# A change to a kernel

A Trainium2 kernel in raw Bass. Each change is traced through the code before it is run; then its result is given, and at the end why.

## The inputs

From the reference program:

~~~python
kernel_name = 'mk_conv_preact_d2_conv_nchw256_r2_c597e8'
~~~

The reference program's inputs, by name, type and shape:

~~~text
x: float32 [4, 128, 112, 112]
L0_conv_ln_gamma: float32 [128]
L0_conv_ln_beta: float32 [128]
L0_conv_w_qkv: float32 [384, 128]
L0_conv_b_qkv: float32 [384]
L0_conv_w_out: float32 [128, 128]
L0_conv_b_out: float32 [128]
L1_conv_Wqkv: float32 [128, 384]
L1_conv_bqkv: float32 [384]
L1_conv_dw_w: float32 [128, 1, 3, 3]
L1_conv_dw_b: float32 [128]
L1_conv_Wproj: float32 [128, 128]
L1_conv_bproj: float32 [128]
L1_conv_bn1_g: float32 [128]
L1_conv_bn1_b: float32 [128]
L1_conv_bn1_m: float32 [128]
L1_conv_bn1_v: float32 [128]
L1_conv_alpha1: float32 [1]
L1_conv_Wfc1: float32 [128, 1024]
L1_conv_bfc1: float32 [1024]
L1_conv_Wfc2: float32 [1024, 128]
L1_conv_bfc2: float32 [128]
L1_conv_bn2_g: float32 [128]
L1_conv_bn2_b: float32 [128]
L1_conv_bn2_m: float32 [128]
L1_conv_bn2_v: float32 [128]
L1_conv_alpha2: float32 [1]
~~~

## The kernel

This version passes the check below. Parts that the changes do not touch are left out, as marked.

~~~python
from contextlib import ExitStack
import numpy as np
import concourse.bass as bass
from concourse import mybir
F32 = mybir.dt.float32
BF16 = mybir.dt.bfloat16
F32R = mybir.dt.float32r
ALU = mybir.AluOpType
ACT = mybir.ActivationFunctionType
AX = mybir.AxisListType
P = 128
NIMG, C, H, W = 4, 128, 112, 112
# ... lines 13 to 15 left out
STRIPS = H // STRIP_ROWS
STRIP = STRIP_ROWS * W
GROUP_PAIRS = (4, 3)
GROUP_FIRST = (0, 4)
GROUPS = 2 * STRIPS
NG = NIMG * GROUPS
QUADS = 4
VCOLS = 2 * (HD + 1)
BLOCK_ROWS = 4
# ... lines 25 to 30 left out
GN_STRIP = 12
# ... lines 32 to 43 left out
GN_EPS, LN_EPS, BN_EPS = 1e-5, 1e-5, 1e-5
# ... lines 45 to 48 left out
CMATS = ["ident", "gmat", "cmask", "bias_lk", "bias_lv"]
def build(nc, x_d, vec_d, fc1b_d, dw_d, wm_d, cm_d, w1_d, w2_d, sel_d, out_d):
    with ExitStack() as ctx:
# ... lines 52 to 55 left out
        x1_d = nc.dram_tensor("x1", (NIMG, C, HW), F32, kind="Internal").ap()
# ... lines 57 to 66 left out
        pws = [sb(f"pw_{n}", [P, 2, P], F32R) for n in ("hi", "lo")]
        ctxs = [sb(f"ctx_{n}", [P, NIMG, P], F32R) for n in ("hi", "lo")]
        ident16 = sb("ident16", [P, P], BF16)
# ... lines 70 to 73 left out
        mv = sb("mv", [P, 2, 2])
        gmv = sb("gmv", [P, 2, 2])
        gdev = sb("gdev", [P, 2])
        gvar = sb("gvar", [P, 2])
        gc = sb("gc", [P, 2, NIMG, 2])
        ctxm = sb("ctxm", [P, P])
        gpar = sb("gpar", [P, NIMG, 2])
        def v(name, n=1):
            k = VEC.index(name)
            return vec[:, k:k + n]
        def wmat(name):
            return wm[:, WMATS.index(name), :]
        def cmat(name):
            return cm[:, CMATS.index(name), :]
# ... lines 88 to 104 left out
        qs = sb("qs", [P, 2, 8, 64], F32, stack_b)
        mx = sb("mx", [P, 2, P], BF16, stack_b)
        xg = sb("xg", [P, 2, 512], F32, stack_b)
# ... lines 108 to 113 left out
        xns = [sb(f"xn_{n}", [P, 2, 512], F32R, stack_b) for n in ("hi", "lo")]
        kx = sb("kx", [P, 2, 8, 2, 64], F32, stack_b)
        q16 = sb("q16", [P, 2, 8, 64], BF16, stack_b)
        k16 = sb("k16", [P, 2, 8, 2, 64], BF16, stack_b)
        mt16 = sb("mt16", [P, 2, P], BF16, stack_b)
        prob = sb("prob", [P, QUADS, 8, 64], F32, stack_b)
        rden = sb("rden", [P, 2, 4, 8], F32, stack_b)
        oh = sb("oh", [P, 2, 512], F32, stack_b)
        ot = sb("ot", [P, 2, 512], F32, stack_b)
# ... lines 123 to 144 left out
        bank = [ctx.enter_context(nc.psum_tensor(f"bank{n}", [P, 512], F32)) for n in range(8)]
# ... lines 146 to 148 left out
        xb_loaded = sem("xb_loaded")
# ... lines 150 to 170 left out
        gvar_ready = sem("gvar_ready")
        grs_ready = sem("grs_ready")
        gcoef_ready = sem("gcoef_ready")
        xg_ready = sem("xg_ready")
# ... lines 175 to 184 left out
        q_ready = sem("q_ready")
        k_mm = sem("k_mm")
        k_ready = sem("k_ready")
        v_mm = sem("v_mm")
        v_ready = sem("v_ready")
        q16_ready = sem("q16_ready")
# ... lines 191 to 193 left out
        mt_mm = sem("mt_mm")
        mt_ready = sem("mt_ready")
        st_mm = sem("st_mm")
        prob_ready = sem("prob_ready")
        pv_mm = sem("pv_mm")
        rden_ready = sem("rden_ready")
        oh_ready = [sem(f"oh_ready{n}") for n in range(2)]
        ot_mm = sem("ot_mm")
        ot_ready = sem("ot_ready")
        out_mm = sem("out_mm")
        ob_ready = sem("ob_ready")
        x1_ready = sem("x1_ready")
# ... lines 206 to 243 left out
        def windows(s, gg):
            w0, n = 2 * GROUP_FIRST[gg], 2 * GROUP_PAIRS[gg]
            a = ximg[:, bass.ds(s * STRIP, STRIP)]
            return a.rearrange("p (r w c) -> p w r c", r=WIN, w=W // WIN)[:, w0:w0 + n]
        def by_window(t, gg):
            n = 2 * GROUP_PAIRS[gg]
            return t[:, 0:64 * n].rearrange("p (w r c) -> p w r c", r=WIN, c=WIN)
# ... lines 251 to 254 left out
                    def near(k, g=(i * STRIPS + s) * 2 + gg if isinstance(s, int) else None):
                        return g is None or 0 <= g + k < NG
# ... lines 257 to 264 left out
        def strip_after(i, s, k):
            return (i + 1, s + k - STRIPS) if isinstance(s, int) and s + k >= STRIPS else (i, s + k)
        def strip_back(i, s):
            return (i - 1, STRIPS - 1) if isinstance(s, int) and s == 0 else (i, s - 1)
        def norms_at(i):
            return ((0, i + 1),) * (i + 1 < NIMG) + ((1, i - 1),) * (i > 0)
        def at_norms(i, s):
            return isinstance(s, int) and s == GN_STRIP
# ... lines 273 to 275 left out
                    def near(k, b=i * BLOCKS + h * 4 + u if isinstance(h, int) else None):
                        return b is None or 0 <= b + k < NB
# ... lines 278 to 292 left out
        def value_blocks(gg):
            n = GROUP_PAIRS[gg]
            for w2 in range(2):
                for s in range(2):
                    src = bank[7][64 * w2:64 * w2 + 64, 0:P * n]\
                        .rearrange("p (t j s d) -> p t j s d", j=QUADS, s=2, d=HD)[:, :, :, s, :]
                    yield vx[64 * s:64 * s + 64, gg, w2:2 * n:2, :, (HD + 1) * s:(HD + 1) * s + HD], src
        def hold(eng):
            eng.sem_inc(waits_passed, 1)
        block = ctx.enter_context(nc.Block())
        @block.sync
        def _(sp):
            for dst, src in ((vec, vec_d), (fc1b, fc1b_d), (dw, dw_d), (wm, wm_d), (cm, cm_d)):
                sp.dma_start(dst[:], src).then_inc(consts_loaded, 16)
# ... lines 307 to 317 left out
            def swap_strip(i, s):
                S = i * STRIPS + s
                sp.wait_ge(x1_summed, S + 1)
                hold(sp)
# ... lines 322 to 324 left out
                hold(sp)
                if not (isinstance(s, int) and S == 0):
                    sp.wait_ge(xb_loaded, S * 16)
                hold(sp)
                src = x_d[i + 1] if i + 1 < NIMG else x1_d[0]
                sp.dma_start(ximg[:, bass.ds(s * STRIP, STRIP)],
                             src[:, bass.ds(s * STRIP, STRIP)]).then_inc(xb_loaded, 16)
            load_xs(0, 0)
            for i in range(NIMG):
# ... lines 334 to 340 left out
                with sp.Fori(1, STRIPS - GN_LEAD) as s:
                    if more:
                        sp.wait_ge(xs_done, s + (i * STRIPS + GN_LEAD))
                        hold(sp)
# ... lines 345 to 352 left out
            def load_next(i, h, sp_, base):
                s = h * 2 + sp_
                if not (isinstance(h, int) and base + h == 0):
                    sp.wait_ge(xl_loaded[sp_], (base + h) * 16)
                hold(sp)
                src = x1_d[i + 1] if i + 1 < NIMG else x1_d[0]
                sp.dma_start(ximg[:, bass.ds(s * STRIP, STRIP)],
                             src[:, bass.ds(s * STRIP, STRIP)]).then_inc(xl_loaded[sp_], 16)
            def freed_c(i, h):
                for sp_ in range(2):
                    sp.wait_ge(tfull_ready, h * 2 + (i * STRIPS + sp_ + 1))
                    hold(sp)
# ... lines 365 to 369 left out
            def store(i, b, bb, B):
                sp.wait_ge(y_ready, B + 1)
                hold(sp)
# ... lines 373 to 383 left out
        def _(pool):
# ... lines 385 to 387 left out
            g.memset(mx[:], 0.0).then_inc(ones_set, 1)
# ... lines 389 to 392 left out
            def gn_coef(n, kinds):
                pool.wait_ge(gvar_ready, n + 1)
                hold(pool)
                for k, image in kinds:
                    m = g.tensor_tensor(gc[:, k, image, 0:1], gvar[:, k:k + 1], neghalf[:, 0:1], ALU.pow)
                m.then_inc(grs_ready, 1)
                pool.wait_ge(grs_ready, n + 1)
                for k, image in kinds:
                    m = g.tensor_scalar(gc[:, k, image, 1:2], gmv[:, k, 0:1], -1.0, gc[:, k, image, 0:1],
                                        ALU.mult, ALU.mult)
                m.then_inc(gcoef_ready, 1)
            def ln_rstd(G, gg):
                n = GROUP_PAIRS[gg]
                pool.wait_ge(lnmv_ready, G + 1)
                hold(pool)
# ... lines 408 to 411 left out
            def xn_low(G, gg):
                n = P * GROUP_PAIRS[gg]
                pool.wait_ge(xn_ready, G + 1)
                g.tensor_tensor(xns[1][:, gg, 0:n], xn[:, gg, 0:n], xns[0][:, gg, 0:n].bitcast(F32),
                                ALU.subtract).then_inc(xnl_ready, 1)
            def cast_k(G, gg):
                n = GROUP_PAIRS[gg]
# ... lines 419 to 430 stand in the diff
                xw = windows(s, gg)
# ... lines 432 to 449 stand in the diff
            g.memset(oring[:], 0.0).then_inc(oring_clear, 1)
            def low_strips(h0, h1):
                with pool.Fori(h0, h1) as h:
                    for sp in range(2):
# ... lines 454 to 459 left out
            def residual_d(B, b, bb):
                pool.wait_ge(wb_ready, B + 1)
                hold(pool)
                g.tensor_tensor(xw[:, bb, :], wb[:, bb, :], ximg[:, bass.ds(b * BLOCK, BLOCK)],
                                ALU.add).then_inc(xw_ready, 1)
            def step_d(Q, B, u, near, at):
                i, b = at(0)
                if isinstance(b, int) and b == BLOCKS - 4:
                    pool.wait_ge(tap_ready, (B + 1) * NTAP)
                    hold(pool)
# ... lines 470 to 480 left out
        def _(act):
            a = nc.scalar
            act.wait_ge(consts_loaded, 16 * NCONST)
            a.activation(pws[0][:], wm[:, 0:2, :], ACT.Copy)
            a.activation(lws[0][:], wm[:, WMATS.index("lwq"):WMATS.index("lwq") + 4, :], ACT.Copy)\
                .then_inc(weights_hi, 1)
            act.wait_ge(par_ready, 1)
            def late_high():
                act.wait_ge(late_loaded, 32)
                a.activation(w1s[0][:], w1f[:], ACT.Copy)
# ... lines 491 to 496 stand in the diff
                a.activation(xn[:, gg, 0:n], bank[5][:, 0:n], ACT.Identity, bias=v("beta"),
                             scale=v("gamma"))
                a.activation(xns[0][:, gg, 0:n], bank[5][:, 0:n], ACT.Identity, bias=v("beta"),
                             scale=v("gamma")).then_inc(xn_ready, 1)
# ... lines 501 to 507 stand in the diff
                act.wait_ge(k_mm, G + 1)
                kp = bank[4][:, 0:n].rearrange("p (w k) -> p w k", k=64)
                a.activation(kx[:, gg, 0:n // 64, 0, :], kp, ACT.Identity, bias=par_("bk_lo"),
# ... lines 511 to 521 stand in the diff
                for j in range(QUADS):
                    m = a.activation(prob[:, j, 0:n // 64].rearrange("p w q -> p (w q)"), bank[j][:, 0:n], ACT.Exp)
                m.then_inc(prob_ready, 1)
# ... lines 525 to 563 stand in the diff
                a.activation(tsth[:, sp, :], tfull[:, sp, :], ACT.Copy).then_inc(tsth_ready, 1)
            def strip_c(S):
                for cc, (_, n) in enumerate(KV_CHUNKS):
                    K = S * len(KV_CHUNKS) + cc
# ... lines 568 to 579 left out
            def tb_high(B, bb):
                act.wait_ge(tf_ready, B + 1)
                a.activation(tbh[:, bb, :], tf[:, bb, :], ACT.Copy).then_inc(tbh_ready, 1)
            def q_high(B, bb, prev=True, n=4):
# ... lines 584 to 586 left out
                a.activation(qf[:], bank[n][:, 0:BLOCK], ACT.Relu, bias=v("blq"))
                a.activation(qh[:, bb, :], bank[n][:, 0:BLOCK], ACT.Relu, bias=v("blq"))\
                    .then_inc(qh_ready, 1)
            def o_read(B, u, prev=True, after=True, n=4):
                act.wait_ge(o_mm, B + 1)
                rows = bank[n][:, 0:BLOCK].rearrange("p (r c) -> p r c", c=W)
                for ring, row in ring_copies(u, prev, after):
                    a.activation(oring[:, ring, 1:W + 1], rows[:, row, :], ACT.Copy)
                a.activation(oring[:, ring_rows(u), 1:W + 1], rows, ACT.Copy).then_inc(o_ready, 1)
            def dw_high(B):
                act.wait_ge(tap_ready, (B + 1) * NTAP)
                a.activation(dwh[:], bank[5][:, 0:BLOCK], ACT.Copy).then_inc(dwh_ready, 1)
            def scaled_x(i, b, bb):
                a.activation(ub[:, bb, :], ximg[:, bass.ds(b * BLOCK, BLOCK)], ACT.Identity,
                             bias=gpar[:, i, 1:2], scale=gpar[:, i, 0:1]).then_inc(u_ready, 1)
            def t1_high(B, bb):
                act.wait_ge(t1_ready, B + 1)
                a.activation(t1h[:, bb, :], t1[:, bb, :], ACT.Copy).then_inc(t1h_ready, 1)
                a.activation(wb[:, bb, :], t1[:, bb, :], ACT.Identity, bias=par_("K2"),
                             scale=par_("s2")).then_inc(wb_ready, 1)
            def hidden(B, j):
                H = B * NF + j
                act.wait_ge(h_mm, H + 1)
                if j not in SPLIT_J:
                    a.activation(hw[:, WHOLE_J.index(j), :], bank[j % FC1_BANKS][:, 0:BLOCK], ACT.Gelu,
                                 bias=fc1b[:, j:j + 1]).then_inc(hf_ready, 1)
# ... lines 613 to 616 left out
                a.activation(hf[:, k % 2, :], bank[j % FC1_BANKS][:, 0:BLOCK], ACT.Gelu,
                             bias=fc1b[:, j:j + 1]).then_inc(hf_ready, 1)
                act.wait_ge(hf_ready, H + 1)
                a.activation(hh[:, k, :], hf[:, k % 2, :], ACT.Copy).then_inc(hh_ready, 1)
            def step_d(Q, B, u, near, at):
# ... lines 622 to 632 left out
                if near(4):
                    b = at(4)[1]
                    o_read(B + 4, u, prev=not (isinstance(b, int) and b == 0),
                           after=not (isinstance(b, int) and b == BLOCKS - 1))
# ... lines 637 to 654 left out
        def _(dve):
            d = nc.vector
            dve.wait_ge(consts_loaded, 16 * NCONST)
            d.tensor_copy(ident16[:], cmat("ident"))
            dve.wait_ge(ones_set, 3)
            d.tensor_copy(sel16[:].rearrange("p a b -> p (a b)"), sel_f[:]).then_inc(consts_cast, 1)
            d.tensor_scalar(par_("bq_s"), v("bq"), float(HD) ** -0.5, None, ALU.mult)
            d.tensor_tensor(par_("bk_lo"), v("bk"), v("mask_lo"), ALU.mult)
            d.tensor_tensor(par_("bk_hi"), v("bk"), v("mask_hi"), ALU.mult)
            d.tensor_scalar(par_("s1"), v("v1"), BN_EPS, None, ALU.add).then_inc(par_sq, 1)
            d.tensor_scalar(par_("s2"), v("v2"), BN_EPS, None, ALU.add).then_inc(par_sq, 1)
# ... lines 666 to 670 left out
            d.tensor_tensor(par_("r1"), par_("r1"), v("g1"), ALU.mult)
            d.tensor_tensor(par_("r2"), par_("r2"), v("g2"), ALU.mult).then_inc(par_chain, 1)
            dve.wait_ge(par_chain, 3)
            d.tensor_tensor(par_("B1"), v("m1"), par_("r1"), ALU.mult)
            d.tensor_tensor(par_("B2"), v("m2"), par_("r2"), ALU.mult)
            d.tensor_tensor(par_("s1"), par_("r1"), v("a1"), ALU.add)
            d.tensor_tensor(par_("s2"), par_("r2"), v("a2"), ALU.add).then_inc(par_chain, 1)
# ... lines 678 to 681 left out
            d.tensor_tensor(par_("cb"), bank[7][:, 0:1], v("bproj"), ALU.add).then_inc(par_chain, 1)
            dve.wait_ge(par_chain, 5)
            d.scalar_tensor_tensor(par_("K1"), par_("cb"), par_("s1"), par_("B1"), ALU.mult, ALU.add)
            d.scalar_tensor_tensor(par_("K2"), v("bfc2"), par_("s2"), par_("B2"), ALU.mult, ALU.add)\
                .then_inc(par_ready, 1)
            dve.wait_ge(weights_hi, 1)
            d.tensor_tensor(pws[1][:], wm[:, 0:2, :], pws[0][:].bitcast(F32), ALU.subtract)
# ... lines 689 to 691 left out
            def late_low():
                dve.wait_ge(late_hi, 1)
                d.tensor_tensor(w1s[1][:], w1f[:], w1s[0][:].bitcast(F32), ALU.subtract)
                for k, j in enumerate(SPLIT_J):
                    m = d.tensor_tensor(w2s[1][:, k, :], w2[:, j, :], w2s[0][:, k, :].bitcast(F32), ALU.subtract)
                m.then_inc(late_lo, 1)
            def norm_moments(kinds):
                for k, image in kinds:
                    if k == 1:
                        dve.wait_ge(x1_summed, (image + 1) * STRIPS)
                    elif image == 0:
                        dve.wait_ge(gst_ready, 1)
                    else:
# ... lines 705 to 730 stand in the diff
                for t in range(n):
                    m = d.bn_stats(lnst[:, gg, t, :], bank[5][:, P * t:P * t + P])
                m.then_inc(lnst_ready, 1)
            def ln_moments(G, gg):
                n = GROUP_PAIRS[gg]
                dve.wait_ge(lnst_ready, G + 1)
                hold(dve)
                for t in range(n):
                    m = d.bn_aggr(lnmv[:, gg, t, :], lnst[:, gg, t, :])
                m.then_inc(lnmv_ready, 1)
            def ln_norm(G, gg):
                n = GROUP_PAIRS[gg]
                dve.wait_ge(lnrs_ready, G + 1)
                for t in range(n):
                    m = d.tensor_scalar(xc[:, gg, P * t:P * t + P], bank[5][:, P * t:P * t + P],
                                        lnmv[:, gg, t, 0:1], lnrs[:, gg, t:t + 1], ALU.subtract, ALU.mult)
                m.then_inc(xc_ready, 1)
            def v_evac(G, gg):
                dve.wait_ge(v_mm, G + 1)
# ... lines 750 to 759 stand in the diff
                for j in range(QUADS):
                    m = d.tensor_reduce(mx[:, gg, 32 * j:32 * j + 2 * n],
                                        bank[j][:, 0:P * n].rearrange("p (e k) -> p e k", k=64), AX.X, ALU.max)
# ... lines 763 to 775 stand in the diff
            def bn_halves(dst, src):
                for h in range(2):
                    m = d.bn_stats(dst(h), src[:, h * BLOCK:(h + 1) * BLOCK])
                return m
            def next_stats(i, n):
                dve.wait_ge(xs_loaded, (i * STRIPS + n + 1) * 16)
                hold(dve)
                bn_halves(lambda h: gst1[:, bass.ds(n * 2 + h, 1), :].rearrange("p a c -> p (a c)"), xs)\
                    .then_inc(xs_done, 1)
            def strip_stats(i, s, done):
                dve.wait_ge(x1_ready, done)
                hold(dve)
# ... lines 788 to 803 stand in the diff
                if norms:
# ... lines 805 to 846 stand in the diff
            m.then_inc(gst_ready, 1)
# ... lines 848 to 856 stand in the diff
                if i == 0:
                    dve.wait_ge(xb_loaded, ((NIMG - 1) * STRIPS + s + 1) * 16)
                else:
                    dve.wait_ge(xl_loaded[sp], ((i - 1) * (STRIPS // 2) + h + 1) * 16)
                hold(dve)
                if not (i == 0 and isinstance(h, int) and h == 0):
                    dve.wait_ge(tstl_ready, i * STRIPS + s - 1)
                d.tensor_scalar(tfull[:, sp, :], ximg[:, bass.ds(s * STRIP, STRIP)], gc[:, 1, i, 0:1],
                                gc[:, 1, i, 1:2], ALU.mult, ALU.add).then_inc(tfull_ready, 1)
            def strip_c(S):
                for cc, (_, n) in enumerate(KV_CHUNKS):
                    dve.wait_ge(kv_mm, S * len(KV_CHUNKS) + cc + 1)
                    src = bank[2 + cc][:, 0:2 * P * n].rearrange("p (t c) -> p t c", c=2 * P)
                    bias = cm[:, CMATS.index("bias_lk"):CMATS.index("bias_lk") + 2, :]\
                        .rearrange("p (a b) c -> p a (b c)", a=1).to_broadcast([P, n, 2 * P])
                    d.tensor_tensor(kv[:, cc, 0:n].rearrange("p t b c -> p t (b c)"), src, bias,
                                    ALU.add).then_inc(kv_ready, 1)
            def context_masked(i):
# ... lines 875 to 877 left out
                d.tensor_tensor(ctxm[:], bank[6 + i % 2][:, 0:P], cmat("cmask"), ALU.mult).then_inc(ctxm_ready, 1)
# ... lines 879 to 883 left out
            dve.wait_ge(gcoef_ready, NIMG + 1)
            norm_strip(0, 0, 0)
            norm_strip(0, 0, 1)
            for i in range(NIMG):
                def pair(h):
                    for sp in range(2):
                        strip_c(i * STRIPS + h * 2 + sp)
                        if i == 0 and isinstance(h, int) and h == 0 and sp == 0:
                            strip_stats(NIMG - 1, STRIPS - 1, NG)
                        if not (isinstance(h, int) and h == STRIPS // 2 - 1):
                            norm_strip(i, h + 1, sp)
                        elif i + 1 < NIMG:
                            if i + 1 == NIMG - 1 and sp == 0:
                                dve.wait_ge(gcoef_ready, NIMG + 2)
                            norm_strip(i + 1, 0, sp)
                pair(0)
                with dve.Fori(1, STRIPS // 2 - 1) as h:
                    pair(h)
# ... lines 902 to 909 stand in the diff
                if u % 2 == 0:
                    dve.wait_ge(xl_loaded[u % 4 // 2], ((NIMG - 1) * QUADS_D + Q + u // 4 + 1) * 16)
                    hold(dve)
                d.tensor_scalar(tf[:, bb, :], ximg[:, bass.ds(b * BLOCK, BLOCK)], gc[:, 1, image, 0:1],
                                gc[:, 1, image, 1:2], ALU.mult, ALU.add).then_inc(tf_ready, 1)
# ... lines 915 to 922 left out
            def taps(B, u, k0, k1, image, last=False, first=False):
                acc = bank[5][:, 0:BLOCK].rearrange("p (r c) -> p r c", c=W)
                for k in range(k0, k1):
                    dy, dx = TAPS[k]
                    if k == 0:
# ... lines 928 to 930 left out
                        if last:
                            dve.wait_ge(pad_ready, image + 1)
                    else:
                        dve.wait_ge(tap_ready, B * NTAP + k)
                    src = oring[:, BLOCK_ROWS * u + dy:BLOCK_ROWS * (u + 1) + dy, dx:dx + W]
                    if k == 0:
                        m = d.tensor_scalar(acc, src, dw[:, k:k + 1], None, ALU.mult)
                    else:
                        m = d.scalar_tensor_tensor(acc, src, dw[:, k:k + 1], acc, ALU.mult, ALU.add)
# ... lines 940 to 944 left out
            def mix(B, bb):
                dve.wait_ge(u_ready, B + 1)
                dve.wait_ge(proj_mm, B + 1)
                d.scalar_tensor_tensor(t1[:, bb, :], bank[4][:, 0:BLOCK], par_("s1"), ub[:, bb, :],
                                       ALU.mult, ALU.add).then_inc(t1_ready, 1)
# ... lines 950 to 953 left out
            def finish(B, S, bb, reuse):
                if reuse:
# ... lines 956 to 958 left out
                d.scalar_tensor_tensor(yb[:, bb, :], bank[6 + bb][:, 0:BLOCK], par_("s2"), xw[:, bb, :],
                                       ALU.mult, ALU.add).then_inc(y_ready, 1)
            def step_d(Q, B, u, near, at):
# ... lines 962 to 967 left out
                def taps_ahead(k0, k1):
                    if near(2):
                        image, b = at(2)
                        taps(B + 2, (u + 2) % 4, k0, k1, image, isinstance(b, int) and b == BLOCKS - 1)
# ... lines 972 to 983 left out
            d.tensor_scalar(gpar[:, :, 0], gc[:, 1, :, 0], par_("s1"), None, ALU.mult)
            d.tensor_scalar(gpar[:, :, 1], gc[:, 1, :, 1], par_("s1"), par_("K1"), ALU.mult, ALU.add)\
# ... lines 986 to 1009 left out
        def _(pe):
            mm = nc.tensor.matmul
            tr = nc.tensor.transpose
            pe.wait_ge(consts_loaded, 16 * NCONST)
# ... lines 1014 to 1028 stand in the diff
                for t in range(GROUP_PAIRS[gg]):
                    m = tr(bank[5][:, P * t:P * t + P], xg[:, gg, P * t:P * t + P], cmat("ident"))
                m.then_inc(xt_mm, 1)
            def ln_back(G, gg):
                pe.wait_ge(xc_ready, G + 1)
                for t in range(GROUP_PAIRS[gg]):
                    m = tr(bank[5][:, P * t:P * t + P], xc[:, gg, P * t:P * t + P], cmat("ident"))
                m.then_inc(xnt_mm, 1)
            def split_mm(out, w, x, start=True, stop=True):
                mm(out, w[0], x[0], start=start, stop=False)
                mm(out, w[1], x[0], start=False, stop=False)
                return mm(out, w[0], x[1], start=False, stop=stop)
            def project_k(G, gg):
                n = P * GROUP_PAIRS[gg]
                split_mm(bank[4][:, 0:n], [w[:, 1, :] for w in pws], [x[:, gg, 0:n] for x in xns])\
# ... lines 1044 to 1050 stand in the diff
                    c = slice(P * t, P * t + P)
                    m = mm(bank[7][:, c], xn[:, gg, c], wmat("wv"), start=True, stop=True)
                m.then_inc(v_mm, 1)
            def quad_rows(j):
                return slice(32 * j, 32 * j + 32)
            def score_rows(G, gg, reuse):
                pe.wait_ge(q16_ready, G + 1)
                pe.wait_ge(k16_ready, G + 1)
                if reuse:
                    pe.wait_ge(prob_ready, G)
                for w in range(2 * GROUP_PAIRS[gg]):
                    t, w2 = w // 2, w % 2
                    for j in range(QUADS):
                        m = mm(bank[j][64 * w2:64 * w2 + 64, P * t:P * t + P], q16[quad_rows(j), gg, w, :],
                               k16[quad_rows(j), gg, w, :, :].rearrange("p s k -> p (s k)"), start=True, stop=True)
# ... lines 1066 to 1072 stand in the diff
                    for j in range(QUADS):
                        mm(bank[j][:, P * t:P * t + P], sel16[quad_rows(j), t, :], mt16[quad_rows(j), gg, :],
                           start=(t == 0), stop=True, skip_group_check=True)
                for w in range(2 * GROUP_PAIRS[gg]):
                    for j in range(QUADS):
                        m = mm(bank[j][:, 64 * w:64 * w + 64],
                               kx[quad_rows(j), gg, w, :, :].rearrange("p s k -> p (s k)"),
                               qs[quad_rows(j), gg, w, :], start=False, stop=True, skip_group_check=True)
                m.then_inc(st_mm, 1)
            def attend(G, gg, h):
                for t in range(2 * h, min(2 * h + 2, GROUP_PAIRS[gg])):
                    for j in range(QUADS):
                        for w2 in range(2):
                            c = (t % 2) * QUADS * VCOLS + j * VCOLS
                            m = mm(bank[6 + h][64 * w2:64 * w2 + 64, c:c + VCOLS],
                                   prob[:, j, 2 * t + w2, :], vx[:, gg, 2 * t + w2, j, :], start=True, stop=True)
                m.then_inc(pv_mm, 1)
            def out_transpose(G, gg):
# ... lines 1091 to 1097 stand in the diff
                pe.wait_ge(ot_ready, G + 1)
                mm(bank[4][:, 0:n], wmat("wout"), ot[:, gg, 0:n], start=True, stop=True).then_inc(out_mm, 1)
            def prologue():
                ln_transpose(0, 0)
                ln_back(0, 0)
# ... lines 1103 to 1162 stand in the diff
                t0, n = KV_CHUNKS[cc]
                for t in range(n):
                    c = slice(P * (t0 + t), P * (t0 + t) + P)
                    for k, (x, w) in enumerate(((tsth, lws[0]), (tsth, lws[1]), (tstl, lws[0]))):
                        if cc == 0 and t == 0 and k == 2:
                            pe.wait_ge(tstl_ready, S + 1)
                        m = mm(bank[2 + cc][:, 2 * P * t:2 * P * t + 2 * P], x[:, sp, c],
                               w[:, 1:3, :].rearrange("p a b -> p (a b)"), start=(k == 0), stop=(k == 2))
                m.then_inc(kv_mm, 1)
            def context(i, K, cc, first=False, last=False):
                n = KV_CHUNKS[cc][1]
                pe.wait_ge(krel_ready, K + 1)
                for t in range(n):
                    m = mm(bank[6 + i % 2][:, 0:P], krel[:, cc, t, :], kv[:, cc, t, 1, :],
                           start=(first and t == 0), stop=(last and t == n - 1), skip_group_check=True)
                m.then_inc(ctx_mm, 1)
            def strip_c(i, s, sp):
                S = i * STRIPS + s
                start = isinstance(s, int) and s == 0
# ... lines 1182 to 1193 left out
            pe.wait_ge(ob_ready, NG)
            for i in range(NIMG):
                strip_c(i, 0, 0)
                strip_c(i, 1, 1)
                with pe.Fori(1, STRIPS // 2) as h:
# ... lines 1199 to 1206 stand in the diff
            def lq(B, bb, n=4):
                pe.wait_ge(tbh_ready, B + 1)
                pe.wait_ge(tbl_ready, B + 1)
                split_mm(bank[n][:, 0:BLOCK], [w[:, 0, :] for w in lws],
                         [tbh[:, bb, :], tbl[:, bb, :]]).then_inc(lq_mm, 1)
            def attention_out(B, image, bb, n=4):
                pe.wait_ge(ql_ready, B + 1)
                split_mm(bank[n][:, 0:BLOCK], [c[:, image, :] for c in ctxs], [qh[:, bb, :], ql[:, bb, :]])\
                    .then_inc(o_mm, 1)
            def project(B):
                pe.wait_ge(dwl_ready, B + 1)
                split_mm(bank[4][:, 0:BLOCK], [w[:, 3, :] for w in lws], [dwh[:], dwl[:]])\
                    .then_inc(proj_mm, 1)
            def fc1(B, bb, j):
# ... lines 1221 to 1225 left out
                split_mm(out, [x[:, P * j:P * j + P] for x in w1s], [t1h[:, bb, :], t1l[:, bb, :]])\
                    .then_inc(h_mm, 1)
            def fc2(B, bb, j):
                out = bank[6 + bb][:, 0:BLOCK]
                first, last = j == 0, j == NF - 1
                if j in SPLIT_J:
                    k = SPLIT_J.index(j)
                    pe.wait_ge(hl_ready, B * NS + k + 1)
                    m = split_mm(out, [w[:, k, :] for w in w2s], [hh[:, k, :], hl[:, k, :]],
                                 start=first, stop=last)
                else:
                    pe.wait_ge(hf_ready, B * NF + j + 1)
                    m = mm(out, w2[:, j, :], hw[:, WHOLE_J.index(j), :], start=first, stop=last)
# ... lines 1239 to 1271 left out
def _constants():
    eye = np.eye(P, dtype=np.float32)
    grp = np.arange(P) // (C // 32)
    gmat = (grp[:, None] == grp[None, :]).astype(np.float32) * np.float32(0.25)
# ... lines 1276 to 1281 left out
    return eye, gmat, cmask, sel, mask_lo, np.float32(1) - mask_lo
def kernel(**inputs):
# ... lines 1284 to 1286 left out
    eye, gmat, cmask, sel, mask_lo, mask_hi = _constants()
# ... lines 1288 to 1290 left out
    col = {
# ... lines 1292 to 1298 left out
        "bv": bqkv[2 * C:][o], "blq": lb[0:C],
# ... lines 1300 to 1306 left out
    cmats = {
        "ident": eye, "gmat": gmat, "cmask": cmask,
# ... lines 1309 to 1329 left out
~~~

## The check

Each version is built for the chip and then run in the instruction-level simulator with its race detector on. The run must end, and the outputs must be finite and agree with the reference within bounds. A version can fail by a data race, a semaphore race, a deadlock, NaN or inf, wrong values, a read of memory that it has not written, or a refusal by the build. The simulator fills memory that was never written with NaN and refuses most reads of bytes that still belong to an earlier tile.

## Change 1, to the kernel above

~~~diff
--- before.py
+++ after.py
@@ -419,12 +419,17 @@
                 pool.wait_ge(k_ready, G + 1)
                 hold(pool)
                 g.tensor_copy(k16[:, gg, 0:2 * n], kx[:, gg, 0:2 * n]).then_inc(k16_ready, 1)
+            def cast_q(G, gg):
+                n = GROUP_PAIRS[gg]
+                pool.wait_ge(q_ready, G + 1)
+                hold(pool)
+                g.tensor_copy(q16[:, gg, 0:2 * n], qs[:, gg, 0:2 * n]).then_inc(q16_ready, 1)
             def prologue():
                 ln_rstd(0, 0)
                 xn_low(0, 0)
                 ln_rstd(1, 1)
+                cast_q(0, 0)
                 cast_k(0, 0)
-                xn_low(1, 1)
             def residual(G, s, gg):
                 pool.wait_ge(ob_ready, G + 1)
                 hold(pool)
@@ -432,18 +437,20 @@
                 g.tensor_tensor(xw, xw, by_window(ob[:, gg, :], gg), ALU.add).then_inc(x1_ready, 1)
             def step(G, i, s, gg, near):
                 ng = 1 - gg
+                if near(1):
+                    xn_low(G + 1, ng)
+                if near(-2):
+                    residual(G - 2, strip_back(i, s)[1], gg)
                 if near(2):
                     ln_rstd(G + 2, gg)
                 if near(1):
+                    cast_q(G + 1, ng)
                     cast_k(G + 1, ng)
-                if near(2):
-                    xn_low(G + 2, gg)
-                if near(-1):
-                    residual(G - 1, strip_back(i, s)[1] if gg == 0 else s, ng)
                 if at_norms(i, s) and gg == 0:
                     gn_coef(i + 1, norms_at(i))
             def epilogue():
-                residual(NG - 1, STRIPS - 1, 1)
+                for gg in range(2):
+                    residual(NG - 2 + gg, STRIPS - 1, gg)
             gn_coef(0, ((0, 0),))
             group_loop(pool, step, prologue, epilogue)
             pool.wait_ge(ob_ready, NG)
@@ -491,6 +498,12 @@
                 for k, j in enumerate(SPLIT_J):
                     m = a.activation(w2s[0][:, k, :], w2[:, j, :], ACT.Copy)
                 m.then_inc(late_hi, 1)
+            def gn_apply(G, image, s, gg):
+                if image > 0 and gg == 0:
+                    act.wait_ge(xb_loaded, ((image - 1) * STRIPS + s + 1) * 16)
+                    hold(act)
+                a.activation(by_window(xg[:, gg, :], gg), windows(s, gg), ACT.Identity, bias=gc[:, 0, image, 1:2],
+                             scale=gc[:, 0, image, 0:1]).then_inc(xg_ready, 1)
             def xn_evac(G, gg):
                 n = P * GROUP_PAIRS[gg]
                 act.wait_ge(xnt_mm, G + 1)
@@ -501,7 +514,7 @@
             def q_evac(G, gg):
                 n = P * GROUP_PAIRS[gg]
                 act.wait_ge(q_mm, G + 1)
-                a.activation(qs[:, gg, 0:n // 64].rearrange("p w q -> p (w q)"), bank[6][:, 0:n], ACT.Identity,
+                a.activation(qs[:, gg, 0:n // 64].rearrange("p w q -> p (w q)"), bank[7][:, 0:n], ACT.Identity,
                              bias=par_("bq_s"), scale=float(HD) ** -0.5).then_inc(q_ready, 1)
             def k_evac(G, gg):
                 n = P * GROUP_PAIRS[gg]
@@ -511,11 +524,6 @@
                              scale=v("mask_lo"))
                 a.activation(kx[:, gg, 0:n // 64, 1, :], kp, ACT.Identity, bias=par_("bk_hi"),
                              scale=v("mask_hi")).then_inc(k_ready, 1)
-            def v_evac(G, gg):
-                act.wait_ge(v_mm, G + 1)
-                for dst, src in value_blocks(gg):
-                    m = a.activation(dst, src, ACT.Copy)
-                m.then_inc(v_ready, 1)
             def exps(G, gg):
                 n = P * GROUP_PAIRS[gg]
                 act.wait_ge(st_mm, G + 1)
@@ -525,39 +533,42 @@
             def ot_evac(G, gg):
                 n = P * GROUP_PAIRS[gg]
                 act.wait_ge(ot_mm, G + 1)
-                a.activation(ot[:, gg, 0:n], bank[6][:, 0:n], ACT.Identity, bias=v("bv")).then_inc(ot_ready, 1)
-            def ob_evac(G, gg, reuse):
+                a.activation(ot[:, gg, 0:n], bank[4][:, 0:n], ACT.Identity, bias=v("bv")).then_inc(ot_ready, 1)
+            def ob_evac(G, gg):
                 n = P * GROUP_PAIRS[gg]
                 act.wait_ge(out_mm, G + 1)
-                if reuse:
-                    act.wait_ge(x1_ready, G - 1)
                 a.activation(ob[:, gg, 0:n], bank[4][:, 0:n], ACT.Identity, bias=v("bout"))\
                     .then_inc(ob_ready, 1)
             def prologue():
+                act.wait_ge(gcoef_ready, 1)
+                gn_apply(0, 0, 0, 0)
+                gn_apply(1, 0, 0, 1)
                 xn_evac(0, 0)
+                gn_apply(2, 0, 1, 0)
                 q_evac(0, 0)
                 k_evac(0, 0)
-                v_evac(0, 0)
                 xn_evac(1, 1)
             def step(G, i, s, gg, near):
                 ng = 1 - gg
+                if near(-2):
+                    ot_evac(G - 2, gg)
+                    ob_evac(G - 2, gg)
+                if near(3):
+                    if at_norms(i, s) and gg == 1:
+                        act.wait_ge(gcoef_ready, i + 2)
+                    gn_apply(G + 3, *strip_after(i, s, 1 + gg), ng)
                 if near(1):
                     q_evac(G + 1, ng)
                     k_evac(G + 1, ng)
-                if near(-1):
-                    ot_evac(G - 1, ng)
                 exps(G, gg)
-                if gg == 1 and near(1):
-                    v_evac(G + 1, ng)
-                if near(-1):
-                    ob_evac(G - 1, ng, near(-3))
                 if near(2):
                     xn_evac(G + 2, gg)
                 if i == 0 and at_norms(i, s) and gg == 0:
                     late_high()
             def epilogue():
-                ot_evac(NG - 1, 1)
-                ob_evac(NG - 1, 1, True)
+                for gg in range(2):
+                    ot_evac(NG - 2 + gg, gg)
+                    ob_evac(NG - 2 + gg, gg)
             group_loop(act, step, prologue, epilogue)
             def high_strip(S, sp):
                 act.wait_ge(tfull_ready, S + 1)
@@ -705,26 +716,20 @@
                         dve.wait_ge(xs_done, image * STRIPS)
                     m = d.bn_aggr(mv[:, k, :], gst1[:] if k == 0 else gst2[:, image % 2])
                 m.then_inc(gmv_ready, 1)
-            def norm_spread(n, kinds):
+            def norm_spread(n, kinds, b):
                 k0, k1 = kinds[0][0], kinds[-1][0] + 1
                 dve.wait_ge(gmean_mm, n + 1)
-                d.tensor_copy(gmv[:, k0:k1, :], bank[7][:, 440 + 2 * k0:440 + 2 * k1].rearrange("p (k c) -> p k c", c=2))\
+                d.tensor_copy(gmv[:, k0:k1, :], bank[b][:, 440 + 2 * k0:440 + 2 * k1].rearrange("p (k c) -> p k c", c=2))\
                     .then_inc(gdev1, 1)
                 dve.wait_ge(gdev1, n * 2 + 1)
                 d.tensor_tensor(gdev[:, k0:k1], mv[:, k0:k1, 0], gmv[:, k0:k1, 0], ALU.subtract).then_inc(gdev1, 1)
                 dve.wait_ge(gdev1, n * 2 + 2)
                 d.tensor_tensor(gdev[:, k0:k1], gdev[:, k0:k1], gdev[:, k0:k1], ALU.mult).then_inc(gdev_ready, 1)
-            def norm_variance(n, kinds):
+            def norm_variance(n, kinds, b):
                 k0, k1 = kinds[0][0], kinds[-1][0] + 1
                 dve.wait_ge(gvar_mm, n + 1)
-                d.scalar_tensor_tensor(gvar[:, k0:k1], bank[7][:, 444 + k0:444 + k1], GN_EPS, gmv[:, k0:k1, 1],
+                d.scalar_tensor_tensor(gvar[:, k0:k1], bank[b][:, 444 + k0:444 + k1], GN_EPS, gmv[:, k0:k1, 1],
                                        ALU.add, ALU.add).then_inc(gvar_ready, 1)
-            def gn_apply(G, image, s, gg):
-                if image > 0 and gg == 0:
-                    dve.wait_ge(xb_loaded, ((image - 1) * STRIPS + s + 1) * 16)
-                    hold(dve)
-                d.tensor_scalar(by_window(xg[:, gg, :], gg), windows(s, gg), gc[:, 0, image, 0:1],
-                                gc[:, 0, image, 1:2], ALU.mult, ALU.add).then_inc(xg_ready, 1)
             def ln_stats(G, gg):
                 n = GROUP_PAIRS[gg]
                 dve.wait_ge(xt_mm, G + 1)
@@ -750,10 +755,6 @@
                 for dst, src in value_blocks(gg):
                     m = d.tensor_copy(dst, src)
                 m.then_inc(v_ready, 1)
-            def cast_q(G, gg):
-                n = GROUP_PAIRS[gg]
-                dve.wait_ge(q_ready, G + 1)
-                d.tensor_copy(q16[:, gg, 0:2 * n], qs[:, gg, 0:2 * n]).then_inc(q16_ready, 1)
             def maxima(G, gg):
                 n = GROUP_PAIRS[gg]
                 dve.wait_ge(smax_mm, G + 1)
@@ -763,13 +764,13 @@
                 m.then_inc(max_ready, 1)
             def mt_evac(G, gg):
                 dve.wait_ge(mt_mm, G + 1)
-                d.tensor_copy(mt16[:, gg, :], bank[7][:, 448:512].bitcast(BF16)).then_inc(mt_ready, 1)
+                d.tensor_copy(mt16[:, gg, :], bank[6][:, 448:512].bitcast(BF16)).then_inc(mt_ready, 1)
             def normalise(G, gg, h):
                 k = min(2, GROUP_PAIRS[gg] - 2 * h)
-                dve.wait_ge(pv_mm, G * 2 + 1 + h)
+                dve.wait_ge(pv_mm, G * 2 + 2 - h)
                 src = bank[6 + h][:, 0:k * QUADS * VCOLS].rearrange("p (t e c) -> p t e c", e=8, c=HD + 1)
                 d.reciprocal(rden[:, gg, 2 * h:2 * h + k, :], src[:, :, :, HD]).then_inc(rden_ready, 1)
-                dve.wait_ge(rden_ready, G * 2 + 1 + h)
+                dve.wait_ge(rden_ready, G * 2 + 2 - h)
                 r = rden[:, gg, 2 * h:2 * h + k, :].unsqueeze(3).to_broadcast([P, k, 8, HD])
                 dst = oh[:, gg, 2 * P * h:2 * P * h + P * k].rearrange("p (t e c) -> p t e c", e=8, c=HD)
                 d.tensor_tensor(dst, src[:, :, :, 0:HD], r, ALU.mult).then_inc(oh_ready[h], 1)
@@ -788,16 +789,13 @@
                 bn_halves(lambda h: gst2[:, i % 2, bass.ds(s * 2 + h, 1), :].rearrange("p a c -> p (a c)"),
                           ximg[:, bass.ds(s * STRIP, STRIP)]).then_inc(x1_summed, 1)
             def prologue():
-                gn_apply(0, 0, 0, 0)
-                gn_apply(1, 0, 0, 1)
                 ln_stats(0, 0)
                 ln_moments(0, 0)
-                gn_apply(2, 0, 1, 0)
                 ln_norm(0, 0)
                 ln_stats(1, 1)
                 ln_moments(1, 1)
                 ln_norm(1, 1)
-                cast_q(0, 0)
+                v_evac(0, 0)
             def step(G, i, s, gg, near):
                 ng = 1 - gg
                 norms = at_norms(i, s) and gg == 0
@@ -805,42 +803,36 @@
                     norm_moments(norms_at(i))
                 maxima(G, gg)
                 if near(-1):
-                    normalise(G - 1, ng, 0)
+                    normalise(G - 1, ng, 1)
+                if near(2):
+                    ln_stats(G + 2, gg)
                 if norms:
-                    norm_spread(i + 1, norms_at(i))
+                    norm_spread(i + 1, norms_at(i), 6)
                 mt_evac(G, gg)
                 if norms:
-                    norm_variance(i + 1, norms_at(i))
+                    norm_variance(i + 1, norms_at(i), 6)
                 if i + 1 < NIMG and isinstance(s, int) and s == 0:
                     next_stats(i, gg)
                 if near(2):
-                    ln_stats(G + 2, gg)
+                    ln_moments(G + 2, gg)
                 if near(-1):
-                    normalise(G - 1, ng, 1)
-                if near(2):
-                    ln_moments(G + 2, gg)
-                if near(3):
-                    if at_norms(i, s) and gg == 1:
-                        dve.wait_ge(gcoef_ready, i + 2)
-                    gn_apply(G + 3, *strip_after(i, s, 1 + gg), ng)
+                    normalise(G - 1, ng, 0)
+                if gg == 1 and near(-2):
+                    strip_stats(*strip_back(i, s), G - 1)
                 if near(2):
                     ln_norm(G + 2, gg)
                 if near(1):
-                    cast_q(G + 1, ng)
-                if gg == 0:
                     v_evac(G + 1, ng)
-                    if i + 1 < NIMG and not (isinstance(s, int) and (s == 0 or s >= GN_STRIP)):
+                if i + 1 < NIMG:
+                    if gg == 0 and not (isinstance(s, int) and (s == 0 or s >= GN_STRIP)):
                         next_stats(i, s + 2)
-                else:
-                    if near(-2):
-                        strip_stats(*strip_back(i, s), G - 1)
-                    if i + 1 < NIMG and isinstance(s, int) and s == 0:
+                    if gg == 1 and isinstance(s, int) and s == 0:
                         next_stats(i, 2)
-                    if i == 0 and isinstance(s, int) and s == STRIPS - 1:
-                        late_low()
+                if gg == 1 and i == 0 and isinstance(s, int) and s == STRIPS - 1:
+                    late_low()
             def epilogue():
+                normalise(NG - 1, 1, 1)
                 normalise(NG - 1, 1, 0)
-                normalise(NG - 1, 1, 1)
             for s in range(STRIPS):
                 dve.wait_ge(x0_loaded[s % 2], 16 * (s // 2 + 1))
                 m = bn_halves(lambda h: gst1[:, s * 2 + h, :], ximg[:, s * STRIP:(s + 1) * STRIP])
@@ -848,9 +840,8 @@
             dve.wait_ge(par_ready, 1)
             hold(dve)
             norm_moments(((0, 0),))
-            norm_spread(0, ((0, 0),))
-            norm_variance(0, ((0, 0),))
-            dve.wait_ge(gcoef_ready, 1)
+            norm_spread(0, ((0, 0),), 6)
+            norm_variance(0, ((0, 0),), 6)
             group_loop(dve, step, prologue, epilogue)
             def norm_strip(i, h, sp):
                 s = h * 2 + sp
@@ -902,8 +893,8 @@
                 pair(STRIPS // 2 - 1)
                 if i == 0:
                     norm_moments(((1, NIMG - 1),))
-                    norm_spread(NIMG + 1, ((1, NIMG - 1),))
-                    norm_variance(NIMG + 1, ((1, NIMG - 1),))
+                    norm_spread(NIMG + 1, ((1, NIMG - 1),), 7)
+                    norm_variance(NIMG + 1, ((1, NIMG - 1),), 7)
                 else:
                     context_masked(i - 1)
             def norm_block(Q, u, image, b, bb):
@@ -1014,15 +1005,15 @@
             pe.wait_ge(consts_cast, 1)
             mm(bank[7][:, 0:1], wmat("wproj"), v("dwb"), start=True, stop=True).then_inc(cb_mm, 1)
             pe.wait_ge(weights_lo, 1)
-            def group_means(n, kinds):
+            def group_means(n, kinds, b):
                 k0, k1 = kinds[0][0], kinds[-1][0] + 1
                 pe.wait_ge(gmv_ready, n + 1)
-                mm(bank[7][:, 440 + 2 * k0:440 + 2 * k1], cmat("gmat"), mv[:, k0:k1, :].rearrange("p k c -> p (k c)"),
+                mm(bank[b][:, 440 + 2 * k0:440 + 2 * k1], cmat("gmat"), mv[:, k0:k1, :].rearrange("p k c -> p (k c)"),
                    start=True, stop=True).then_inc(gmean_mm, 1)
-            def group_variances(n, kinds):
+            def group_variances(n, kinds, b):
                 k0, k1 = kinds[0][0], kinds[-1][0] + 1
                 pe.wait_ge(gdev_ready, n + 1)
-                mm(bank[7][:, 444 + k0:444 + k1], cmat("gmat"), gdev[:, k0:k1], start=True, stop=True)\
+                mm(bank[b][:, 444 + k0:444 + k1], cmat("gmat"), gdev[:, k0:k1], start=True, stop=True)\
                     .then_inc(gvar_mm, 1)
             def ln_transpose(G, gg):
                 pe.wait_ge(xg_ready, G + 1)
@@ -1044,7 +1035,7 @@
                     .then_inc(k_mm, 1)
             def project_q(G, gg):
                 n = P * GROUP_PAIRS[gg]
-                split_mm(bank[6][:, 0:n], [w[:, 0, :] for w in pws], [x[:, gg, 0:n] for x in xns])\
+                split_mm(bank[7][:, 0:n], [w[:, 0, :] for w in pws], [x[:, gg, 0:n] for x in xns])\
                     .then_inc(q_mm, 1)
             def project_v(G, gg):
                 for t in range(GROUP_PAIRS[gg]):
@@ -1066,7 +1057,7 @@
                 m.then_inc(smax_mm, 1)
             def transpose_maxima(G, gg):
                 pe.wait_ge(max_ready, G + 1)
-                tr(bank[7][:, 448:512].bitcast(BF16), mx[:, gg, :], ident16[:]).then_inc(mt_mm, 1)
+                tr(bank[6][:, 448:512].bitcast(BF16), mx[:, gg, :], ident16[:]).then_inc(mt_mm, 1)
             def score_cols(G, gg):
                 pe.wait_ge(mt_ready, G + 1)
                 for t in range(GROUP_PAIRS[gg]):
@@ -1091,7 +1082,7 @@
                 pe.wait_ge(oh_ready[0], G + 1)
                 pe.wait_ge(oh_ready[1], G + 1)
                 for t in range(GROUP_PAIRS[gg]):
-                    m = tr(bank[6][:, P * t:P * t + P], oh[:, gg, P * t:P * t + P], cmat("ident"))
+                    m = tr(bank[4][:, P * t:P * t + P], oh[:, gg, P * t:P * t + P], cmat("ident"))
                 m.then_inc(ot_mm, 1)
             def out_project(G, gg):
                 n = P * GROUP_PAIRS[gg]
@@ -1103,60 +1094,57 @@
                 pe.wait_ge(xn_ready, 1)
                 ln_transpose(1, 1)
                 pe.wait_ge(xnl_ready, 1)
+                project_q(0, 0)
                 project_k(0, 0)
-                project_q(0, 0)
+                pe.wait_ge(q_ready, 1)
                 project_v(0, 0)
                 ln_back(1, 1)
             def step(G, i, s, gg, near):
                 ng = 1 - gg
                 norms = at_norms(i, s) and gg == 0
                 score_rows(G, gg, near(-1))
+                if near(-2):
+                    out_transpose(G - 2, gg)
                 pe.wait_ge(v_ready, G + 1)
                 if near(-1):
-                    attend(G - 1, ng, 0)
                     attend(G - 1, ng, 1)
-                if norms:
-                    group_means(i + 1, norms_at(i))
                 if near(2):
                     pe.wait_ge(xn_ready, G + 2)
                     ln_transpose(G + 2, gg)
+                if near(-2):
+                    out_project(G - 2, gg)
+                if near(-1):
+                    attend(G - 1, ng, 0)
                 if norms:
-                    group_variances(i + 1, norms_at(i))
+                    group_means(i + 1, norms_at(i), 6)
+                    group_variances(i + 1, norms_at(i), 6)
                 transpose_maxima(G, gg)
                 if near(1):
                     pe.wait_ge(xnl_ready, G + 2)
+                    if near(-1):
+                        pe.wait_ge(oh_ready[1], G)
+                    project_q(G + 1, ng)
                     if near(-2):
                         pe.wait_ge(ob_ready, G - 1)
                     project_k(G + 1, ng)
-                    if near(-1):
-                        pe.wait_ge(oh_ready[0], G)
-                    project_q(G + 1, ng)
                 score_cols(G, gg)
-                if near(-1):
-                    if near(1):
-                        pe.wait_ge(q_ready, G + 2)
-                    out_transpose(G - 1, ng)
-                if norms:
-                    pe.wait_ge(gvar_ready, i + 2)
                 if near(1):
+                    pe.wait_ge(q_ready, G + 2)
                     project_v(G + 1, ng)
-                if near(-1):
-                    if near(1):
-                        pe.wait_ge(k_ready, G + 2)
-                    out_project(G - 1, ng)
                 if near(2):
                     ln_back(G + 2, gg)
             def epilogue():
-                G = NG - 1
-                pe.wait_ge(prob_ready, G + 1)
-                pe.wait_ge(v_ready, G + 1)
-                attend(G, 1, 0)
-                attend(G, 1, 1)
-                out_transpose(G, 1)
-                pe.wait_ge(ob_ready, G)
-                out_project(G, 1)
-            group_means(0, ((0, 0),))
-            group_variances(0, ((0, 0),))
+                out_transpose(NG - 2, 0)
+                pe.wait_ge(prob_ready, NG)
+                pe.wait_ge(v_ready, NG)
+                attend(NG - 1, 1, 1)
+                out_project(NG - 2, 0)
+                attend(NG - 1, 1, 0)
+                pe.wait_ge(ob_ready, NG - 1)
+                out_transpose(NG - 1, 1)
+                out_project(NG - 1, 1)
+            group_means(0, ((0, 0),), 6)
+            group_variances(0, ((0, 0),), 6)
             group_loop(pe, step, prologue, epilogue)
             NK = len(KV_CHUNKS)
             def lkv(S, sp, cc):
@@ -1199,8 +1187,8 @@
                     for sp in range(2):
                         strip_c(i, h * 2 + sp, sp)
                 if i == 0:
-                    group_means(NIMG + 1, ((1, NIMG - 1),))
-                    group_variances(NIMG + 1, ((1, NIMG - 1),))
+                    group_means(NIMG + 1, ((1, NIMG - 1),), 7)
+                    group_variances(NIMG + 1, ((1, NIMG - 1),), 7)
                     pe.wait_ge(gvar_ready, NIMG + 2)
             for cc in range(NK - CTX_LAG, NK):
                 context(NIMG - 1, NIMG * STRIPS * NK - NK + cc, cc, last=(cc == NK - 1))
~~~

### Trace

1. The hunks, in order.
- Pool: `cast_q` arrives (`qs`→`q16`). `xn_low` moves one group later. The residual lags 2 groups, and the epilogue does two residuals.
- ACT: `gn_apply` arrives (`ximg`→`xg`). `q_evac` reads bank 7 and `ot_evac` reads bank 4. `v_evac` leaves. `ob_evac` loses its `x1_ready` wait. The output stages lag 2.
- DVE: `gn_apply` and `cast_q` leave. The norm statistics and `mt_evac` read bank 6 (bank 7 for the late norm). `normalise` takes half 1 first. `v_evac` runs for every group.
- PE: q goes to bank 7, the mean/variance and maxima transposes to bank 6, and the output transpose to bank 4. The step and epilogue are reordered, and the `gvar_ready` and `k_ready` waits leave the step.

2. Do the half counts match the new order? PE issues `attend(G-1, ng, 1)` before `attend(G-1, ng, 0)`, so for group g `pv_mm` reaches 2g+1 with half 1 and 2g+2 with half 0. `normalise` waits `G * 2 + 2 - h`, which gives 2g+1 for h=1 and 2g+2 for h=0. `rden_ready` follows the same order. The counts agree for g=0 (1, 2) and for the epilogue.

3. `ob_evac` lost `act.wait_ge(x1_ready, G - 1)`. Can `ob[gg]` be overwritten under residual(G-4)? `ob_evac(G-2)` follows `out_mm`, and PE reached that through `score_rows(G)`, which waits `q16_ready` G+1. Pool gives that in step G-1, in `cast_q(G)`, after `residual(G-3)` in its queue. Each Q7 core takes Pool instructions in turn, and completion joins all eight cores, so residual(G-4) has ended.

4. `q16` changes writer to Pool. `cast_q(G+1)` waits `q_ready` G+2, which follows `project_q(G+1)`, and that lies on PE after `score_rows(G-1)`, the last reader of that slot. `qs[ng]` is rewritten by `q_evac(G+1)`. Its readers, `score_cols(G-1)` and `cast_q(G-1)`, lie before `st_mm` G, for which ACT waited in `exps(G-1)`. Both SBUF operands are legal for Pool.

5. `gn_apply` on ACT: is `xg` free?
- Prologue: `gn_apply(2,...)` follows `xn_evac(0,0)`, whose `xnt_mm` 1 lies after `ln_transpose(0,0)`.
- Step 0: `gn_apply(3)` overwrites `xg[1]`. `xn_evac(1,1)` waited `xnt_mm` 2, after `ln_transpose(1,1)`.
- Step 1: group 4 into `xg[0]`. `q_evac(1)` in step 0 waited for `project_q(1)`, which follows `ln_transpose(2,0)`.
- Later steps: `ot_evac(G-2)` waits for step G's output transpose, which is after `ln_transpose(G+1)`.

The coefficients come under `act.wait_ge(gcoef_ready, 1)`, and later under `gcoef_ready, i + 2` at the norm strip. The operands are a per-partition bias and scale, a form the Trainium skill lists for ACTIVATE.

6. Bank 6. `attend(G-1, ng, 0)` writes it, then `transpose_maxima(G)` writes columns 448:512. Might DVE read half 0 while the maxima transpose writes? DVE runs `normalise(G-1, ng, 0)` only after `mt_evac(G)`, which waits for `mt_mm`. The Trainium skill says concurrent accesses to one bank by two engines collide even at disjoint columns, so this order is what matters, and it holds. In a norm step `group_variances` waits `gdev_ready`, which is after the mean is read. `norm_variance` follows `mt_evac` on DVE and precedes `normalise(...,0)`. The next PE write, `attend(G, gg, 0)` in step G+1, sits behind `oh_ready[0]` at G through `out_transpose(G-1)`. This covers the removed `gvar_ready` wait.

7. Bank 7. `v_ready` G+1 precedes `attend(G-1, ng, 1)`. `pe.wait_ge(oh_ready[1], G)` precedes `project_q(G+1)`, and `q_ready` G+2 precedes `project_v`. In the prologue `q_ready` 1 does the same. Each turn of the bank has its wait.

8. Can the new order deadlock? In middle step G, ACT's `ot_evac(G-2)` needs PE's transpose, which needs `q16_ready` G+1 from Pool's step G-1. `ob_evac(G-2)` needs `out_mm`, behind `ln_transpose(G+2)`, whose `xg_ready` G+3 and `xn_ready` G+2 come from ACT's step G-1. Pool's first act, `xn_low(G+1)`, needs `xn_ready` G+2, also from step G-1. DVE's `strip_stats` needs `x1_ready` G-1, from Pool's step G after the early `ob_evac`. No cycle appears. In the prologue `ln_rstd(1, 1)` precedes `cast_q`, so `ln_back(1, 1)` is fed.

9. Bank 4, steady state. Its order is k(G) in step G-1, output transpose G-2, output projection G-2, then k(G+1). `k16_ready` G+1 implies `k_evac(G)` has read before `out_transpose(G-2)`. `ot_ready` G-1 guards `out_project`. `pe.wait_ge(ob_ready, G - 1)` guards `project_k(G+1)`. That last wait sits under `if near(1):`.

10. Bank 4, last trip. With NG = 4·28 = 112 (STRIPS = 14, two groups each), step G=111 runs `out_project(109, 1)`, which writes bank 4 columns 0:384. ACT's `ob_evac(109, 1)` then reads them and raises `ob_ready` to 110. `near(1)` asks whether 112 < 112, which is false, so the `ob_ready` wait is not issued. PE goes on: `attend(110, 0, 0)`, `transpose_maxima` (waits `max_ready` 112), `score_cols` (waits `mt_ready` 112), then the epilogue's `out_transpose(NG - 2, 0)`, which writes bank 4 columns 0:512.

11. Does any wait on that path imply that `ob_evac(109)` has read? `out_transpose(110)` waits only `oh_ready[0]` and `oh_ready[1]` at 111, both from DVE's `normalise(110, ...)` in step 111. DVE's step 111 before those is `maxima`, `normalise` half 1 and `mt_evac`, which wait on `smax_mm`, `pv_mm`, `mt_mm` and DVE's own `rden_ready`. None comes from ACT's step 111. `strip_stats`, which waits `x1_ready` 110 and would imply it, comes after `normalise(G - 1, ng, 0)`. PE's `prob_ready` NG would imply it too, since `exps(111)` follows `ob_evac(109)` on ACT, but `pe.wait_ge(prob_ready, NG)` stands after `out_transpose(NG - 2, 0)`. The later `pe.wait_ge(ob_ready, NG - 1)` guards only group 111. So nothing printed orders ACT's read of bank 4 before PE's rewrite. `group_loop` is partly unseen, and a wait there, such as one on PE between the last step and the epilogue, could still order the pair.

12. Weighing. In practice ACT probably reads early, while PE goes through several DVE round trips, so values may come out right. The ordering is absent all the same, on the same bytes of the same PSUM bank. Steps 2 to 9 show no earlier fault. The forecast is a data race between `ob_evac(NG-3)` and `out_transpose(NG-2)` on bank 4, reported by the race detector.

Verdict before the run: it fails with a data race (chance of passing: 13 in 100).

### Result

The version failed with a data race.

~~~text
PsumBankConflict: PSUM bank conflict (core 0): PE WRITE(bank4) and the earlier Activation READ(bank4) both use PSUM bank 4, partitions 0-31, and nothing orders them: the earlier instruction is Activation instruction #1343 and engine PE is only synchronized with Activation instructions through #1342.
Prior Instruction I-3540 : ACT Activation wait:S[out_mm]>=110 out=[dt.float32@ob_set+512:[[1024, 128], [1, 384]]] in=[dt.float32@bank4_set:[[512, 128], [1, 384]], dt.float32@vec_set+4:[[22, 128], [1, 1]], 1, 0] func=ActivationFunctionType.Identity  update:S[ob_ready]++1
Current Instruction I-16435 :  PE Matmult wait:S[oh_ready1]>=111 out=[dt.float32@bank4_set:[[512, 128], [1, 128]]] in=[dt.float32@cm_set:[[640, 128], [1, 128]], dt.float32@oh_set:[[1024, 128], [1, 128]]] start_tensor_calc=True stop_tensor_calc=True is_transpose=True tile_size=(128, 128) tile_position=(0, 0) 
~~~

## Trying a fix

Steps 10 and 11 of the trace found this fault. The message's Activation instruction #1343 waits `out_mm` >= 110, so it is `ob_evac(109, 1)`; the PE write waiting `oh_ready1` >= 111 is `out_transpose(NG - 2, 0)`. A repair needs `ob_ready` at 110, NG - 2, before that transpose.

~~~diff
--- before.py
+++ after.py
@@ -1135,4 +1135,5 @@
                     ln_back(G + 2, gg)
             def epilogue():
+                pe.wait_ge(ob_ready, NG - 2)
                 out_transpose(NG - 2, 0)
                 pe.wait_ge(prob_ready, NG)
~~~

The count 110 is raised by `ob_evac(109, 1)` itself, which needs only `out_project(109, 1)`, already issued in PE's last step, so no deadlock should follow. The remaining bank 4 turns have `ot_ready`, `ob_ready` at NG - 1 and `ot_ready` again. Banks 6 and 7 are covered by `oh_ready`, `mt_ready` and `v_ready`. The remaining risk is the next phase, where partly unseen code may reuse memory while Pool still runs its two epilogue residuals. Chance of passing: 84 in 100.

The patched version passed the check.

The pass confirms that this one wait closes the race and brings no deadlock, in the simulator; the patched version was not run on a chip. It cures the fault: 110 is the count that the evacuation itself raises. It removes only the overlap of that evacuation with the last even group's output transpose, which is the fault itself; the two-group lag and the new bank plan stay. The forecast's concern about the next phase rested on left-out lines.

## Why change 1 failed

The rule is the message's: a PE write and an ACT read of one PSUM bank in the same 32-partition quadrant need an order. The Trainium skill's PSUM page agrees that such an overlap raises an error and spoils reads. Before the change the output transpose used bank 6, and the epilogue had `pe.wait_ge(ob_ready, G)` before its bank 4 write. A chip lacks the order too; whether the two overlap in time there is not run.

The trace in hindsight. The forecast before the run was right. Steps 10 and 11 decided it, and both hold: the `ob_ready` wait skipped at G = 111, and the lack of any other chain from `ob_evac(109)` to `out_transpose(110)`. The message prints `ob_ready` only as `++1`; the value 110 follows from the code, one increment per `ob_evac`.

Step 11 rested partly on the left-out body of `group_loop`; the result shows that no PE wait there orders the pair. Step 10's 14 strips rest on a left-out constant, and the message's 110 and 111 fit NG = 112. Step 12's "ACT probably reads early" is a guess, not run. The patched version's pass agrees with steps 2 to 9 in the simulator.

To carry over. When a pipelined change gives a PSUM bank a new writer and a longer lag, list the waits that free the bank, find those under a `near(k)` condition, and check in the last trip and the epilogue that something else orders the bank's last reader before its next writer.
